# A change to a kernel

A Trainium2 kernel in raw Bass. Each change is traced through the code before it is run; then its result is given, and at the end why.

## The inputs

From the reference program:

~~~python
kernel_name = 'mk_xattn_ffn_d1_seqx_r8_a8bc39'
~~~

The reference program's inputs, by name, type and shape:

~~~text
x: float32 [8, 128, 256]
ctx_2048: float32 [8, 128, 256]
L0_xattn_Wh: float32 [2, 128, 128]
L0_xattn_wg_w: float32 [256, 256]
L0_xattn_wo_w: float32 [256, 256]
L0_xattn_gn_gamma: float32 [256]
L0_xattn_gn_beta: float32 [256]
L0_ffn_gate_w: float32 [64, 256]
L0_ffn_w_gate_up: float32 [64, 352, 256]
L0_ffn_w_down: float32 [64, 256, 176]
L0_ffn_ws_gate_up: float32 [704, 256]
L0_ffn_ws_down: float32 [256, 352]
~~~

## The kernel

This version passes the check below. Parts that the changes do not touch are left out, as marked.

~~~python
import numpy as np
import concourse.bass as bass
from concourse import mybir
from contextlib import ExitStack
B, S, D = 8, 128, 256
N = B * S
H, HD = 2, 128
KD = D // 128
E, F, TOPK = 64, 176, 6
SF = 2 * F
SC = (128, 128, SF - 256)
SW = 128 * len(SC)
LN_EPS, GN_EPS, TOP_EPS = 1e-5, 1e-3, 1e-20
MAXE = N // 128
BLK = MAXE + 1
COLS = (MAXE - 1) * E
EXTRA = (N * TOPK) // 128
TILES = E + EXTRA
ROW = 272
F1, F2 = 128, F - 128
UG = 64
GUW = 2 * F1 + UG + F2
WROW = KD * GUW + D
R = 16
U = R
GRP = 8
XR = 8
YR = 8
NACC = 4
MC = 4
MW = B * D // MC
LOOK_X, LOOK_R = XR - 1, 3
X_HELD = 2
SORTED = B - 2
NEWTON = 2
SEED = float(0x5f3759df - 2 ** 31)
ZROWS = 8
STEPS = B + 5
RETIRE = 60
LATE_ACC = (1, 2, 0)
KEPT = B - 2
P_BANK, V_BANK, SCORE = (2, 3, 6, 7), (4, 5, 0, 2), (3, 6)
X_BANK, W_BANK = (0, 1, 0, 1), (0, 3, 0, 3)
HALF = 4 * S
def program(nc, x, ctxT, Wh, wg, wo, gam, bet, gw, wa, wb, wsg, wsd, cst, out):
    f32, i32, u32 = mybir.dt.float32, mybir.dt.int32, mybir.dt.uint32
    ALU, ACT, AX = mybir.AluOpType, mybir.ActivationFunctionType, mybir.AxisListType
    xs = nc.dram_tensor("x_slots", [E * N, ROW], f32).ap()
    xm = xs[0:128 * E, :].rearrange("(r e) c -> r e c", e=E)
    acc = [out] + [nc.dram_tensor(f"acc_{j}", [N + 128, D], f32).ap() for j in range(1, NACC)]
    lst_d = nc.dram_tensor("tile_list", [128, 2], i32).ap()
    with ExitStack() as ctx:
        def sb(name, shape, dt=f32):
            return ctx.enter_context(nc.sbuf_tensor(name, shape, dt))
        def sem(name):
            return ctx.enter_context(nc.semaphore(name))
        X = sb("X", [128, B, D])
        CT = sb("CT", [128, H, N])
        XN = sb("XN", [128, B, D])
        XNT = sb("XNT", [128, KD, N])
        PT = sb("PT", [128, H, N])
        HX = sb("HX", [128, B, ROW])
        HN, HID, HE, HW = HX[:, :, 0:D], HX[:, :, D], HX[:, :, D + 1:D + 1 + TOPK], HX[:, :, D + 1 + TOPK:D + 1 + 2 * TOPK]
        VXG = sb("VXG", [128, XR * ROW])
        V = VXG[:, 0:H * B * HD].rearrange("p (h b e) -> p h b e", h=H, b=B)
        XG = VXG[:, :].rearrange("p (g c) -> p g c", g=XR)
        XO = HX
        HT = CT
        WR = XN[:, :, :].rearrange("p b d -> p (b d)").rearrange("p (k n) -> p k n", k=KD)
        KEEP = XNT[:, :, :].rearrange("p k n -> p (k n)")[:, 0:(B - KEPT) * SW].rearrange("p (b c n) -> p b c n", b=B - KEPT, c=len(SC))
        SH = sb("SH", [128, KEPT, D])
        YN = PT[:, :, :].rearrange("p h n -> p (h n)").rearrange("p (b d) -> p b d", b=B)
        WH3 = sb("WH3", [128, 3 * H * HD])
        WH, WHT, WW = (WH3[:, j * H * HD:(j + 1) * H * HD].rearrange("p (h e) -> p h e", h=H) for j in range(3))
        WGS = sb("WGS", [128, 2 * KD * D + KD * 2 * SF])
        WGT = WGS[:, 0:KD * D].rearrange("p (k d) -> p k d", k=KD)
        WOT = WGS[:, KD * D:2 * KD * D].rearrange("p (k d) -> p k d", k=KD)
        WSG = WGS[:, 2 * KD * D:].rearrange("p (k f) -> p k f", k=KD)
        GWT = sb("GWT", [128, KD, E])
        WSD = sb("WSD", [128, len(SC), D])
        GAM = sb("GAM", [128, KD])
        BET = sb("BET", [128, KD])
        CST = sb("CST", [128, 512])
        IDN, TRI, MASK = CST[:, 0:128], CST[:, 128:256], CST[:, 256:512]
        ONE = sb("ONE", [128, 128])
        IOE = sb("IOE", [128, BLK * E])
        THR = sb("THR", [128, COLS])
        RANKS = sb("RANKS", [128, BLK * E])
        SPARE = sb("SPARE", [128, 3])
        PM64 = sb("PM64", [128, 1])
        PMIN = sb("PMIN", [128, 1])
        ZERO = sb("ZERO", [128, 512])
        PID = sb("PID", [128, B], i32)
        SHARE = sb("SHARE", [128, 4, TOPK])
        WT = sb("WT", [128, 4])
        SLOT = sb("SLOT", [128, B, TOPK], i32)
        ATB = sb("ATB", [128, 3 * H * S])
        AT, AT0, AT1 = (ATB[:, j * H * S:(j + 1) * H * S].rearrange("p (h s) -> p h s", h=H) for j in range(3))
        VAL = ATB[:, 0:BLK * E]
        DMP = WH3[:, 0:BLK * E]
        NHALF = sb("NHALF", [128, 1])
# ... lines 102 to 104 left out
        STG = sb("STG", [128, B, 6])
        MVG = sb("MVG", [128, B, 2])
        VE1 = sb("VE1", [128, B])
        VEG = sb("VEG", [128, B])
        VE2 = sb("VE2", [128, 1])
        RSG = sb("RSG", [128, B])
        NBG = sb("NBG", [128, B])
# ... lines 112 to 114 left out
        NH = sb("NH", [128, 1])
        NT = sb("NT", [128, 1], i32)
        NA = sb("NA", [128, 1])
        NY = sb("NY", [128, 1])
        ZG = sb("ZG", [128, 2, KD, 128])
        ZT = sb("ZT", [128, 2, KD, 128])
        NM = sb("NM", [128, 1])
        EX = sb("EX", [128, E])
        ZS = sb("ZS", [128, 1])
        TOP = sb("TOP", [128, 8])
        IDX = sb("IDX", [128, 8], u32)
        HP = sb("HP", [128, 8])
        HS = sb("HS", [128, 2, 8])
        TS = sb("TS", [128, 1])
        TD = sb("TD", [128, 1])
        RT = sb("RT", [128, 1])
        OH = sb("OH", [128, 2, TOPK, E])
        XI = OH[:, :, :, :].rearrange("p n j e -> p (n j e)")[:, 0:BLK * E]
        SEL = sb("SEL", [128, TOPK, E])
        RK = sb("RK", [128, TOPK])
        M = sb("M", [128, 2, E])
        MS = sb("MS", [128, B + 1, E])
        WARM = sb("WARM", [128, 1])
        SEX = sb("SEX", [128, SF])
        SSG = sb("SSG", [128, SF])
        SAC = sb("SAC", [128, SF])
        SACT = sb("SACT", [128, len(SC), 128])
        OVF = sb("OVF", [128, COLS])
        PRE = sb("PRE", [128, COLS])
        LE = sb("LE", [128, COLS])
        CNT = sb("CNT", [128, 1])
        LST = sb("LST", [128, 2], i32)
        XIR = sb("XIR", [128, U], i32)
        TT = sb("TT", [1, 2], i32)
        LROW = sb("LROW", [1, 256], i32)
        IDR = sb("IDR", [128, U], i32)
        YS = YN
        XT = sb("XT", [128, 2, KD, 128])
        SG = sb("SG", [128, 2, 2, 128])
        AC = sb("AC", [128, 2, 2, 128])
        WA = sb("WA", [128, R * WROW])
        WB = sb("WB", [128, R * D])
        SUM = [X[:, :, :].rearrange("p b d -> p (b d)"), CT[:, :, :].rearrange("p h n -> p (h n)"),
               XN[:, :, :].rearrange("p b d -> p (b d)"), WGS[:, 0:B * D]]
        ZROW = WA[:, (R - 3) * WROW:(R - 3) * WROW + ZROWS * ROW]
        RANK, ZB, WO, STB, LOGIT, GATE, UP, SDB = range(8)
        PS = ctx.enter_context(nc.psum_tensor("PS", [128, 8, 512], f32))
        ld = {n: sem("ld_" + n) for n in ("ctx0", "ctx1", "wh", "x0", "x1", "idn", "cst", "wg", "wo", "gb", "gw", "wsg", "wsd")}
        s_const, s_init = sem("s_const"), sem("s_init")
        s_wt, s_wtc, s_ww, s_wwc, s_p, s_pc, s_v, s_vc, s_xn, s_xt, s_xta, s_xtd = (
            sem(n) for n in ("s_wt", "s_wtc", "s_ww", "s_wwc", "s_p", "s_pc", "s_v", "s_vc", "s_xn", "s_xt", "s_xta", "s_xtd"))
        s_sc, s_a, s_wr, s_wrc, s_o = (sem(n) for n in ("s_sc", "s_a", "s_wr", "s_wrc", "s_o"))
        s_zt, s_zg, s_z, s_wo, s_x2, s_h, s_ht, s_htc = (
            sem(n) for n in ("s_zt", "s_zg", "s_z", "s_wo", "s_x2", "s_h", "s_ht", "s_htc"))
        s_lg, s_nm, s_ex, s_m, s_rk, s_slot = (sem(n) for n in ("s_lg", "s_nm", "s_ex", "s_m", "s_rk", "s_slot"))
        s_sgu, s_sex, s_sact, s_st, s_stc, s_sd, s_shc = (
            sem(n) for n in ("s_sgu", "s_sex", "s_sact", "s_st", "s_stc", "s_sd", "s_shc"))
        s_v1, s_r1, s_vg, s_rg, s_nb, s_yn, s_v2, s_r2 = (
            sem(n) for n in ("s_v1", "s_r1", "s_vg", "s_rg", "s_nb", "s_yn", "s_v2", "s_r2"))
        s_cnt, s_list, s_lstd, s_lrow = sem("s_cnt"), sem("s_list"), sem("s_lstd"), sem("s_lrow")
        s_tsc, s_ost, s_share = sem("s_tsc"), sem("s_ost"), sem("s_share")
        s_pos = [sem(f"s_pos{p}") for p in range(TOPK)]
        s_xi, s_xinit, s_wbz = sem("s_xi"), sem("s_xinit"), sem("s_wbz")
        s_dve = sem("s_dve")
        s_w = [sem(f"s_w{u}") for u in range(GRP)]
        s_g = [sem(f"s_g{u}") for u in range(XR)]
        s_og = [sem(f"s_og{u}") for u in range(XR)]
        s_acc = [sem(f"s_acc{u}") for u in range(NACC)]
        s_id, s_xr, s_xt2, s_gate, s_gu, s_sg, s_act, s_d, s_y = (
            sem(n) for n in ("m_id", "m_xr", "m_xt", "m_gate", "m_gu", "m_sg", "m_act", "m_d", "m_y"))
        s_fin, s_turn, s_xturn, s_sp = sem("s_fin"), sem("s_turn"), sem("s_xturn"), sem("s_sp")
        s_sum0, s_sum1, s_sum2, s_sum3 = ([sem(f"s_sum{j}_{c}") for c in range(MC)] for j in range(NACC))
        s_sum = sem("s_sum")
        s_mark, s_tail = sem("s_mark"), sem("s_tail")
        block = ctx.enter_context(nc.Block())
        def late_tiles(eng, T, tile, t=E):
            with eng.If(T > t):
                tile(t // U, t % U)
                if t + 1 < TILES - 1:
                    late_tiles(eng, T, tile, t + 1)
        def sums_of(j):
            return acc[j][0:N, :].rearrange("(b p) d -> p b d", p=128)
        def piece(j, c):
            return SUM[j][:, c * MW:(c + 1) * MW]
        def piece_rows(j, c):
            return piece(j, c).rearrange("p (b d) -> p b d", d=D), sums_of(j)[:, c * B // MC:(c + 1) * B // MC, :]
        def home(t):
            return t % NACC if t < RETIRE else LATE_ACC[(t - RETIRE) % len(LATE_ACC)]
        def on_home(t):
            return t // NACC if t < RETIRE else RETIRE // NACC + (t - RETIRE) // len(LATE_ACC)
        def tile_landed(eng, i, n):
            if not isinstance(i, int):
                ge(eng, s_acc[n % NACC], i * (16 * U // NACC) + 16 * (n // NACC + 1))
            elif i * U + n >= 0:
                eng.wait_ge(s_acc[home(i * U + n)], 16 * (on_home(i * U + n) + 1))
        def scattered(eng, K, j):
            if j in LATE_ACC:
                late = (K + (E - RETIRE + len(LATE_ACC) - 1 - LATE_ACC.index(j))) * 43 // 128
                eng.wait_ge(s_acc[j], late * 16 + 16 * (RETIRE // NACC))
            else:
                eng.wait_ge(s_acc[j], 16 * (RETIRE // NACC))
        def sum_in(eng, j, c, landed):
            here, rows = piece_rows(j, c)
            eng.dma_start(here, rows).then_inc(landed[c], 16)
        def ge(eng, s, v):
            if not isinstance(v, int) or v > 0:
                eng.wait_ge(s, v)
        def rows_loaded(eng, i, w):
            if isinstance(i, int) and i * U + w >= E:
                eng.wait_ge(s_og[w % XR], i * (16 * U // XR) + (16 * (w // XR + 1) - 16 * E // XR))
            else:
                eng.wait_ge(s_g[w % XR], i * (16 * U // XR) + 16 * (w // XR + 1))
        def slot_rows(i, w):
            return (XO if isinstance(i, int) and i * U + w >= E else XG)[:, w % XR, :]
        def heads_of(b):
            return PS[:, 4 + b // 2, (b % 2) * D:(b % 2 + 1) * D]
        @block.sync
        def _(sp):
            def x_in(half):
                sp.dma_start(X[:, 4 * half:4 * half + 4, :], x[:, 4 * half:4 * half + 4, :]).then_inc(ld[f"x{half}"], 16)
            def ctx_in(half):
                cols = slice(half * HALF, (half + 1) * HALF)
                sp.dma_start(CT[:, :, cols], ctxT[:, :, cols]).then_inc(ld[f"ctx{half}"], 16)
            sp.dma_start(WH, Wh).then_inc(ld["wh"], 16)
            sp.dma_start(IDN, cst[:, 0:128]).then_inc(ld["idn"], 16)
            ctx_in(0)
            x_in(0)
# ... lines 242 to 256 left out
            def shared_out(s):
                sp.wait_ge(s_shc, s + 1)
                sp.dma_start(acc[1][s * S:(s + 1) * S, :], SH[:, s, :]).then_inc(s_ost, 16)
            def load(u, e):
                big, rest = ((wa[e], wb[e]) if isinstance(e, int) else
                             (wa[bass.ds(e, 1)].rearrange("o p n -> (o p) n"), wb[bass.ds(e, 1)].rearrange("o p n -> (o p) n")))
                sp.dma_start(WA[:, u * WROW:(u + 1) * WROW], big).then_inc(s_w[u % GRP], 16)
                sp.dma_start(WB[0:F2, u * D:(u + 1) * D], rest).then_inc(s_w[u % GRP], 16)
            def load_next(i, u, e):
                sp.wait_ge(s_d, i * U + (u - R + 1))
                sp.sem_inc(s_sp)
                sp.wait_ge(s_w[u % GRP], i * (32 * U // GRP) + 32 * (u // GRP))
                sp.sem_inc(s_sp)
                load(u, e)
            sp.wait_ge(s_wbz, 1)
            for t in range(R):
                if t == R - 3:
                    sp.wait_ge(s_xinit, 17)
                ge(sp, s_w[t % GRP], 32 * (t // GRP))
                load(t, t)
            for j in range(1, NACC):
                first = KEPT if j == 1 else 0
                sp.dma_start(acc[j][first * S:N + 128, :].rearrange("(p r) d -> p r d", p=128),
                             ZERO[:, 0:D].unsqueeze(1).to_broadcast([128, BLK - first, D])).then_inc(s_init, 16)
            for i in range(4 + KEPT):
                if i < B:
                    sp.wait_ge(s_x2, i + 1)
                    sp.dma_start(out[i * S:(i + 1) * S, :], X[:, i, :]).then_inc(s_ost, 16)
                if i >= 5:
                    shared_out(i - 5)
            def x_first(t):
                if t < TOPK:
                    sp.wait_ge(s_pos[TOPK - 1 - t], 32)
                sp.dma_start(XG[:, t, :], xm[:, t, :]).then_inc(s_g[t], 16)
            sp.wait_ge(s_tsc, 16 * TOPK * SORTED)
            for t in range(4):
                x_first(t)
            shared_out(KEPT - 1)
            sp.wait_ge(s_list, 1)
            sp.dma_start(lst_d, LST[:]).then_inc(s_lstd, 16)
            for t in range(4, XR):
                x_first(t)
            sp.wait_ge(s_lstd, 16)
            sp.dma_start(LROW[:], lst_d.rearrange("(o t) c -> o (t c)", o=1)).then_inc(s_lrow, 16)
            T = sp.value_load(TT[0:1, 0:1], min_val=E, max_val=TILES - 1)
            K = sp.value_load(TT[0:1, 1:2], min_val=0, max_val=TILES - 1 - E)
            sp.wait_ge(s_lrow, 16)
            with sp.Fori(1, E // U) as i:
                for u in range(U):
                    load_next(i, u, i * U + u)
            def load_late(i, u):
                e = sp.value_load(LROW[0:1, bass.ds(i * (2 * U) + (2 * u + 1), 1)], min_val=0, max_val=E - 1)
                load_next(i, u, e)
            load_late(E // U, 0)
            late_tiles(sp, T, lambda i, u: load_late(i + (u + 1) // U, (u + 1) % U))
            scattered(sp, K, 3)
            for c in range(MC):
                if c >= 2:
                    sp.wait_ge(s_sum3[c - 2], 16)
                sum_in(sp, 3, c, s_sum3)
            for j, landed in ((2, s_sum2), (0, s_sum0), (1, s_sum1)):
                scattered(sp, K, j)
                for c in range(MC):
                    sum_in(sp, j, c, landed)
            for c in range(MC):
                here, rows = piece_rows(0, c)
                sp.wait_ge(s_sum, c + 1)
                sp.dma_start(rows, here).then_inc(s_fin, 16)
            sp.wait_ge(s_fin, 16 * MC)
        @block.gpsimd
        def _(pool):
            nc.gpsimd.memset(ZERO[:], 0.0).then_inc(s_init, 2)
            nc.gpsimd.memset(ONE[:], 1.0)
            nc.gpsimd.memset(MS[:, 0, :], 0.0)
            nc.gpsimd.memset(NHALF[:], -0.5)
            nc.gpsimd.memset(HP[:], -1.0)
            nc.gpsimd.memset(HX[:, :, D + 1 + 2 * TOPK:ROW], 0.0)
            nc.gpsimd.iota(PID[:], [[S, B]], base=0, channel_multiplier=1)
            nc.gpsimd.iota(RANKS[:], [[128, BLK], [0, E]], base=0, channel_multiplier=1,
                           allow_small_or_imprecise_dtypes=True)
            nc.gpsimd.iota(SPARE[:, 0:1], [[0, 1]], base=N, channel_multiplier=1,
                           allow_small_or_imprecise_dtypes=True)
            nc.gpsimd.iota(SPARE[:, 1:2], [[0, 1]], base=-N, channel_multiplier=-1,
                           allow_small_or_imprecise_dtypes=True)
            nc.gpsimd.iota(SPARE[:, 2:3], [[0, 1]], base=0, channel_multiplier=E,
                           allow_small_or_imprecise_dtypes=True)
            nc.gpsimd.iota(IOE[:], [[0, BLK], [1, E]], base=0, channel_multiplier=0,
                           allow_small_or_imprecise_dtypes=True)
            nc.gpsimd.iota(THR[:], [[128, MAXE - 1], [0, E]], base=128, channel_multiplier=0,
                           allow_small_or_imprecise_dtypes=True)
            nc.gpsimd.iota(PM64[:], [[0, 1]], base=-E, channel_multiplier=1,
                           allow_small_or_imprecise_dtypes=True).then_inc(s_init, 1)
            pool.wait_ge(s_init, 3)
            nc.gpsimd.tensor_scalar(PMIN[:], PM64[:], float(E), float(E), ALU.add, ALU.min).then_inc(s_const, 1)
# ... lines 351 to 356 left out
            def group_scale(g):
                c = slice(2 * g, 2 * g + 2)
                pool.wait_ge(s_vg, g + 1)
                nc.gpsimd.tensor_tensor(RSG[:, c], VEG[:, c], minus_half[:, 0:2], ALU.pow).then_inc(s_rg, 1)
            group_scale(0)
            for i in range(B + 2):
# ... lines 363 to 365 left out
                for j in range(TOPK):
                    if j == 2 and i == 2:
                        group_scale(3)
                    if j == 2 and i < NEWTON:
                        pool.wait_ge(s_v2, i + 1)
                        ge(pool, s_h, i)
                        nc.gpsimd.tensor_tensor(RS2[:], VE2[:], NHALF[:], ALU.pow).then_inc(s_r2, 1)
                    if 0 <= k < SORTED:
                        if j == 0:
                            if k == 0:
                                pool.wait_ge(s_xinit, 17)
                            pool.wait_ge(s_slot, k + 1)
                        pool.indirect_dma_start(xs, bass.IndirectOffsetOnAxis(ap=SLOT[:, k, j:j + 1], axis=0),
                                                HX[:, k, :], None).then_inc(s_tsc, 16)
            def sorted_rows(k, p):
                pool.indirect_dma_start(xs, bass.IndirectOffsetOnAxis(ap=SLOT[:, k, p:p + 1], axis=0),
                                        HX[:, k, :], None).then_inc(s_pos[p], 16)
            pool.wait_ge(s_slot, B - 1)
# ... lines 384 to 391 left out
            def gather(i, w):
                t = i * U
                pool.wait_ge(s_xi, t + (w - E + 1))
                if t + w >= E + XR:
                    pool.wait_ge(s_act, t + (w - XR + 1))
                pool.sem_inc(s_turn)
                pool.indirect_dma_start(XO[:, w % XR, :].bitcast(i32), None, xs.bitcast(i32),
                                        bass.IndirectOffsetOnAxis(ap=XIR[:, w % U:w % U + 1], axis=0)).then_inc(s_og[w % XR], 16)
            def step(i, u):
                t = i * U
                if isinstance(i, int) and i == 0 and u == 0:
                    pool.wait_ge(s_init, 3 + NACC * 16)
                    pool.wait_ge(s_ost, 16 * (B + KEPT))
                if isinstance(i, int) and i == 0 and u == U - XR:
                    pool.wait_ge(s_tsc, 16 * TOPK * SORTED)
                    for p in range(TOPK):
                        pool.wait_ge(s_pos[p], 32)
                if isinstance(i, int) and i == 0 and u >= U - XR:
                    gather(E // U, u - (U - XR))
                pool.wait_ge(s_id, t + (u + 1))
                pool.sem_inc(s_turn)
                pool.wait_ge(s_y, t + (u + 1))
                if isinstance(i, int):
                    j = home(t + u)
                    ge(pool, s_acc[j], 16 * on_home(t + u))
                else:
                    j = u % NACC
                    ge(pool, s_acc[j], i * (16 * U // NACC) + 16 * (u // NACC))
                pool.sem_inc(s_turn)
                pool.indirect_dma_start(acc[j],
                                        bass.IndirectOffsetOnAxis(ap=IDR[:, u:u + 1], axis=0),
                                        YS[:, u % YR, :], None, compute_op=ALU.add).then_inc(s_acc[j], 16)
            for u in range(U):
# ... lines 425 to 428 left out
            for u in range(U):
                step(E // U - 1, u)
            pool.wait_ge(s_list, 1)
            T = pool.value_load(TT[0:1, 0:1], min_val=E, max_val=TILES - 1)
            def late_step(i, u):
                step(i, u)
                if i * U + u + XR < TILES + LOOK_R:
                    with pool.If(T > i * U + (u + XR - LOOK_R)):
                        gather(i, u + XR)
# ... lines 438 to 441 left out
        def _(act):
            def product(j):
                act.wait_ge(s_p, j + 1)
                nc.scalar.copy(PT[:, j % 2, (j // 2) * HALF:(j // 2 + 1) * HALF], PS[:, P_BANK[j], :]).then_inc(s_pc, 1)
            def value(g):
                act.wait_ge(s_v, g + 1)
                nc.scalar.copy(V[:, :, 2 * g:2 * g + 2, :],
                               PS[:, V_BANK[g], :].rearrange("p (h b e) -> p h b e", h=H, b=2)).then_inc(s_vc, 1)
            def relu_gate(g):
                act.wait_ge(s_wr, g + 1)
                nc.scalar.activation(WR[:, g % 2, (g // 2) * HALF:(g // 2 + 1) * HALF], PS[:, W_BANK[g], :],
                                     ACT.Relu).then_inc(s_wrc, 1)
            def normalise(b):
                act.wait_ge(s_nb, b // 2 + 1)
                nc.scalar.activation(YN[:, b, :], heads_of(b), ACT.Identity,
                                     bias=NBG[:, b:b + 1], scale=RSG[:, b:b + 1]).then_inc(s_yn, 1)
            def affine(b):
                act.wait_ge(s_zt, b + 1)
                ge(act, s_z, b - 1)
                for k in range(KD):
                    last = nc.scalar.activation(ZG[:, b % 2, k, :], PS[:, ZB, k * 128:(k + 1) * 128], ACT.Identity,
                                                bias=BET[:, k:k + 1], scale=GAM[:, k:k + 1])
                last.then_inc(s_zg, 1)
            def rows_in(t, w):
                ge(act, s_xr, t + (w + 1))
                ge(act, s_gu, t + (w - 1))
                nc.scalar.copy(XT[:, w % 2, :, :],
                               PS[:, w % 2, 0:256].rearrange("p (k n) -> p k n", k=KD)).then_inc(s_xt2, 1)
            def hidden_shared(s):
                act.wait_ge(s_st, s + 1)
                if s < KEPT:
                    ge(act, s_sd, s)
                nc.scalar.copy(SACT[:] if s < KEPT else KEEP[:, s - KEPT, :, :],
                               PS[:, STB, 0:SW].rearrange("p (c n) -> p c n", c=len(SC))).then_inc(s_stc, 1)
# ... lines 476 to 535 left out
            def x_load(w, e):
                rows = xm[:, e, :] if isinstance(e, int) else xm[:, bass.ds(e, 1), :].rearrange("r o c -> r (o c)")
                act.dma_start(XG[:, w % XR, :], rows).then_inc(s_g[w % XR], 16)
            def silu(t, w):
                act.wait_ge(s_gate, t + (w + 1))
                ge(act, s_act, t + (w - 1))
                nc.scalar.activation(SG[:, w % 2, 0, :], PS[:, 2 + w % 2, 0:128], ACT.Silu)
                nc.scalar.activation(SG[0:F2, w % 2, 1, :], PS[0:F2, 2 + w % 2, 128:256], ACT.Silu).then_inc(s_sg, 1)
            def step(i, u):
                t = i * U
                silu(t, u + 1)
                if isinstance(i, int) and t + u == X_HELD:
                    act.wait_ge(s_tsc, 16 * TOPK * SORTED)
                    for p in range(TOPK):
                        act.wait_ge(s_pos[p], 32)
                    for w in range(XR, u + LOOK_X):
                        x_next(i, w)
                w = u + LOOK_X
                if not isinstance(i, int) or X_HELD + LOOK_X <= t + w < E:
                    x_next(i, w)
                finish_step(i, u)
            def x_next(i, w):
                t = i * U
                ge(act, s_act, t + (w - XR + 1))
                act.sem_inc(s_xturn)
                x_load(w, t + w)
            def late_step(i, u):
                silu(i * U, u + 1)
                finish_step(i, u)
            def finish_step(i, u):
                t = i * U
                rows_in(t, u + LOOK_R)
                act.wait_ge(s_d, t + (u + 1))
                tile_landed(act, i, u - YR)
                act.wait_ge(s_share, t + (u + 1))
                nc.scalar.activation(YS[:, u % YR, :], PS[:, 6 + u % 2, 0:D], ACT.Copy,
                                     scale=WT[:, u % 4:u % 4 + 1]).then_inc(s_y, 1)
# ... lines 573 to 580 left out
            for u in range(U):
                step(E // U - 1, u)
            act.wait_ge(s_list, 1)
            T = act.value_load(TT[0:1, 0:1], min_val=E, max_val=TILES - 1)
            late_tiles(act, T, late_step)
        @block.vector
        def _(dve):
            count = [0]
            def tick(ins):
                count[0] += 1
                ins.then_inc(s_dve, 1)
                return count[0]
            def need(n):
                dve.wait_ge(s_dve, n)
            def link(ins):
                need(tick(ins))
            v = nc.vector
            def x_stats(half):
                c = slice(4 * half, 4 * half + 4)
                dve.wait_ge(ld[f"x{half}"], 16)
                for b in range(4 * half, 4 * half + 4):
                    n = tick(v.bn_stats(ST1[:, b, :], X[:, b, :]))
                need(n)
                for b in range(4 * half, 4 * half + 4):
                    n = tick(v.bn_aggr(MV1[:, b, :], ST1[:, b, :]))
                need(n)
                v.tensor_scalar(VE1[:, c], MV1[:, c, 1], LN_EPS, None, ALU.add).then_inc(s_v1, 1)
# ... lines 608 to 621 left out
            dve.wait_ge(s_sc, 1)
            link(v.scalar_tensor_tensor(AT0, PS[:, SCORE[0]:SCORE[1] + 1:SCORE[1] - SCORE[0], 0:S],
                                        float(np.float32(1.0) / np.sqrt(np.float32(HD))),
                                        MASK.rearrange("p (h s) -> p h s", h=H), ALU.mult, ALU.mult))
            link(v.scalar_tensor_tensor(AT1, AT0, -1.0, AT0, ALU.mult, ALU.max))
            v.tensor_scalar(AT, AT1, 1.0, None, ALU.max).then_inc(s_a, 1)
            def group_stats(g):
                c = slice(2 * g, 2 * g + 2)
                dve.wait_ge(s_o, g + 1)
                for b in (2 * g, 2 * g + 1):
                    n = tick(v.bn_stats(STG[:, b, :], heads_of(b)))
                need(n)
                for b in (2 * g, 2 * g + 1):
                    n = tick(v.bn_aggr(MVG[:, b, :], STG[:, b, :]))
                need(n)
                v.tensor_scalar(VEG[:, c], MVG[:, c, 1], GN_EPS, None, ALU.add).then_inc(s_vg, 1)
            def group_bias(g):
                c = slice(2 * g, 2 * g + 2)
                dve.wait_ge(s_rg, g + 1)
                v.scalar_tensor_tensor(NBG[:, c], MVG[:, c, 0], -1.0, RSG[:, c], ALU.mult, ALU.mult).then_inc(s_nb, 1)
            def h_rows(b):
                if b < NEWTON:
                    dve.wait_ge(s_r2, b + 1)
                v.tensor_scalar(HN[:, b, :], X[:, b, :], MV2[:, 0:1], (RS2 if b < NEWTON else NY)[:, 0:1],
                                ALU.subtract, ALU.mult).then_inc(s_h, 1)
            def seed_shift():
                return tick(v.tensor_scalar(NT[:], NH[:].bitcast(i32), 1, None, ALU.logical_shift_right))
            def seed():
                return tick(v.tensor_scalar(NY[:].bitcast(i32), NT[:], -1.0, SEED, ALU.mult, ALU.add))
            def square():
                return tick(v.scalar_tensor_tensor(NA[:], NY[:], VE2[:, 0:1], NY[:], ALU.mult, ALU.mult))
            def refine():
                return tick(v.scalar_tensor_tensor(NY[:], NA[:], -1.5, NY[:], ALU.add, ALU.mult))
            def mark_rows():
                dve.wait_ge(s_cnt, 1)
                over = tick(v.tensor_tensor(OVF[:].rearrange("p (k e) -> p k e", e=E),
                                            PS[:, LOGIT, 0:E].unsqueeze(1).to_broadcast([128, MAXE - 1, E]),
                                            THR[:].rearrange("p (k e) -> p k e", e=E), ALU.is_gt))
                v.tensor_tensor(VAL.rearrange("p (k e) -> p k e", e=E),
                                PS[:, LOGIT, 0:E].unsqueeze(1).to_broadcast([128, BLK, E]),
                                RANKS[:].rearrange("p (k e) -> p k e", e=E), ALU.is_gt).then_inc(s_mark, 1)
                need(over)
                upto = tick(v.tensor_tensor_scan(PRE[:], OVF[:], ZERO[:, 0:COLS], 0.0, ALU.add, ALU.add))
                dve.wait_ge(s_mark, 1)
                v.tensor_scalar(DMP, VAL, SPARE[:, 1:2], SPARE[:, 0:1], ALU.mult, ALU.add)
                return upto
            def list_tiles(upto):
                need(upto)
                link(v.tensor_scalar(LE[:], PRE[:], PM64[:, 0:1], 0.0, ALU.is_le, ALU.add, accum_out=CNT[:, 0:1]))
                link(v.tensor_tensor(CNT[:], CNT[:], PMIN[:], ALU.add))
                link(v.tensor_copy(LST[:, 0:1], CNT[:]))
                v.tensor_scalar(TT[:, 0:1], PRE[0:1, COLS - 1:COLS], float(E), None, ALU.add)
                v.tensor_copy(TT[:, 1:2], PRE[0:1, COLS - 1:COLS])
                v.tensor_scalar(LST[:, 1:2], LST[:, 0:1], E - 1, None, ALU.bitwise_and).then_inc(s_list, 1)
            def overflow_rows(part):
                if part == 0:
                    n = tick(v.scalar_tensor_tensor(XI.rearrange("p (k e) -> p k e", e=E),
                                                    RANKS[:].rearrange("p (k e) -> p k e", e=E), float(E),
                                                    IOE[:, 0:E].unsqueeze(1).to_broadcast([128, BLK, E]), ALU.mult, ALU.add))
                elif part == 1:
                    n = tick(v.scalar_tensor_tensor(XI, XI, SPARE[:, 2:3], VAL, ALU.subtract, ALU.mult))
                else:
                    n = tick(v.tensor_scalar(XI, XI, SPARE[:, 2:3], None, ALU.add))
                return n
            group_stats(0)
            group_bias(0)
            dve.wait_ge(s_const, 1)
            v.tensor_copy(HID.bitcast(i32), PID[:])
            for i in range(STEPS):
                b, r, k, s = (j if 0 <= j < B else None for j in (i, i - 1, i - 2, i - 3))
                if i in (2, 3):
                    group_bias(i)
                if b is not None:
                    dve.wait_ge(s_zg, b + 1)
                    dve.wait_ge(s_wrc, 2 * (b // 4) + 2)
                    ge(dve, s_wo, b - 1)
                    v.tensor_tensor(ZT[:, b % 2, :, :], ZG[:, b % 2, :, :], WR[:, :, b * S:(b + 1) * S],
                                    ALU.mult).then_inc(s_z, 1)
                if k is not None:
                    dve.wait_ge(s_rk, k + 1)
                    sel = tick(v.tensor_tensor(SEL[:], OH[:, k % 2, :, :],
                                               PS[:, RANK, 0:E].unsqueeze(1).to_broadcast([128, TOPK, E]), ALU.mult))
                    need(sel)
                    link(v.tensor_reduce(RK[:], SEL[:], AX.X, ALU.add))
                    v.scalar_tensor_tensor(SLOT[:, k, :], RK[:], float(E),
                                           HE[:, k, :] if k < SORTED else HS[:, k % 2, 0:TOPK],
# ... lines 708 to 710 left out
                if r is not None:
                    dve.wait_ge(s_lg, r + 1)
                    v.tensor_reduce(NM[:], PS[:, LOGIT, 0:E], AX.X, ALU.max, negate=True).then_inc(s_nm, 1)
                if b is not None:
                    dve.wait_ge(s_wo, b + 1)
# ... lines 716 to 729 left out
                if r is not None:
# ... lines 731 to 735 left out
                    td = tick(v.scalar_tensor_tensor(TD[:], ZS[:], TOP_EPS, TS[:], ALU.mult, ALU.add))
                newton = b is not None and b >= NEWTON
                if newton:
                    need(mv)
# ... lines 740 to 744 left out
                if r is not None:
# ... lines 746 to 750 left out
                    if r >= SORTED:
                        chosen = HS[:, r % 2, 0:TOPK]
                        link(v.max(HS[:, r % 2, :], HP[:]))
                    oh = tick(v.tensor_tensor(OH[:, r % 2, :, :], IOE[:, 0:E].unsqueeze(1).to_broadcast([128, TOPK, E]),
                                              chosen.unsqueeze(2).to_broadcast([128, TOPK, E]), ALU.is_equal))
# ... lines 756 to 782 left out
                if i == 0:
                    group_bias(1)
                if b is not None and b < NEWTON:
                    h_rows(b)
                if s is not None:
# ... lines 788 to 796 left out
            def rows_to(t, w, col, src):
                c = slice(col, col + 1) if isinstance(col, int) else bass.ds(col, 1)
                v.scalar_tensor_tensor(IDR[:, w % U:w % U + 1], src[:, D:D + 1].bitcast(i32), VAL[:, c], DMP[:, c],
                                       ALU.mult, ALU.add).then_inc(s_id, 1)
                ge(dve, s_y, t + (w - 3))
                v.scalar_tensor_tensor(SHARE[:, w % 4, :], src[:, D + 1:D + 1 + TOPK], IOE[:, c],
                                       src[:, D + 1 + TOPK:D + 1 + 2 * TOPK], ALU.is_equal, ALU.mult,
                                       accum_out=WT[:, w % 4:w % 4 + 1]).then_inc(s_share, 1)
            def hidden(t, w):
                dve.wait_ge(s_sg, t + (w + 1))
                dve.wait_ge(s_gu, t + (w + 1))
                ge(dve, s_d, t + (w - 1))
                v.tensor_tensor(AC[:, w % 2, 0, :], SG[:, w % 2, 0, :], PS[:, 4 + w % 2, 0:128], ALU.mult)
                v.tensor_tensor(AC[0:F2, w % 2, 1, :], SG[0:F2, w % 2, 1, :], PS[UG:UG + F2, 2 + w % 2, 128:256],
                                ALU.mult).then_inc(s_act, 1)
            def overflow_index(i, w):
                col = dve.value_load(LROW[0:1, bass.ds(i * (2 * U) + 2 * w, 1)], min_val=0, max_val=BLK * E - 1)
                v.tensor_copy(XIR[:, w % U:w % U + 1], XI[:, bass.ds(col, 1)]).then_inc(s_xi, 1)
            def step(i, u):
                t = i * U
                w = u + 1
                if isinstance(i, int) and i * U + w >= E:
                    col = dve.value_load(LROW[0:1, bass.ds(i * (2 * U) + 2 * w, 1)], min_val=0, max_val=BLK * E - 1)
                else:
                    col = t + w
                rows_loaded(dve, i, w)
                tile_landed(dve, i, w - U)
                src = slot_rows(i, w)
                rows_to(t, w, col, src)
                hidden(t, w)
                if isinstance(i, int) and i >= E // U:
                    overflow_index(i, u + XR)
            dve.wait_ge(s_g[0], 16)
            rows_to(0, 0, 0, XG[:, 0, :])
            hidden(0, 0)
            for u in range(U):
                step(0, u)
                if u in (2, 4, 6):
                    need(overflow_rows((u - 2) // 2))
                if u == U - XR - 1:
                    dve.wait_ge(s_lrow, 16)
                if u >= U - XR - 1 and u < U - 1:
                    overflow_index(0, E + u - (U - XR - 1))
            with dve.Fori(1, E // U - 1) as i:
                for u in range(U):
                    step(i, u)
            for u in range(U - 1):
                step(E // U - 1, u)
            dve.wait_ge(s_list, 1)
            T = dve.value_load(TT[0:1, 0:1], min_val=E, max_val=TILES - 1)
            step(E // U - 1, U - 1)
            late_tiles(dve, T, step)
            def total(j, k, c):
                return v.tensor_tensor(piece(j, c), piece(j, c), piece(k, c), ALU.add)
            for c in range(MC):
                dve.wait_ge(s_sum3[c], 16)
                dve.wait_ge(s_sum2[c], 16)
                n = tick(total(2, 3, c))
            need(n)
            dve.wait_ge(s_tail, B - KEPT)
            need(tick(v.tensor_tensor(piece(2, MC - 1), piece(2, MC - 1), PS[:, 0, 0:MW], ALU.add)))
            for c in range(MC):
                dve.wait_ge(s_sum0[c], 16)
                n = tick(total(0, 2, c))
            need(n)
            for c in range(MC):
                dve.wait_ge(s_sum1[c], 16)
                total(0, 1, c).then_inc(s_sum, 1)
        @block.tensor
        def _(pe):
            mm, tr = nc.tensor.matmul, nc.tensor.transpose
            def x_rows(g):
                pe.wait_ge(s_xn, 2 * g + 2)
                if g >= 2:
                    pe.wait_ge(s_xta, g - 1)
                for k in range(KD):
                    for b in range(2):
                        last = tr(PS[:, X_BANK[g], (k * 2 + b) * 128:(k * 2 + b + 1) * 128],
                                  XN[:, 2 * g + b, k * 128:(k + 1) * 128], IDN)
                last.then_inc(s_xt, 1)
            def warm(n):
                mm(PS[:, 7, 0:n], ZERO[:, 0:128], ZERO[:, 0:n], start=True, stop=True)
            def product(j):
                mm(PS[:, P_BANK[j], :], WW[:, j % 2, :], CT[:, j % 2, (j // 2) * HALF:(j // 2 + 1) * HALF],
                   start=True, stop=True).then_inc(s_p, 1)
            def value(g):
                for h in range(H):
                    for b in range(2):
                        last = mm(PS[:, V_BANK[g], (h * 2 + b) * 128:(h * 2 + b + 1) * 128],
                                  CT[:, h, (2 * g + b) * S:(2 * g + b + 1) * S], WH[:, h, :], start=True, stop=True)
                last.then_inc(s_v, 1)
            def scores(half):
                for h in range(H):
                    for b in range(4 * half, 4 * half + 4):
                        last = mm(PS[:, SCORE[h], 0:S], PT[:, h, b * S:(b + 1) * S],
                                  XNT[:, h, b * S:(b + 1) * S], start=(b == 0), stop=(b == B - 1))
                return last
            def gate(g):
                if g >= 2:
                    pe.wait_ge(s_wrc, g - 1)
                for k in range(KD):
                    last = mm(PS[:, W_BANK[g], :], WGT[:, k, (g % 2) * 128:(g % 2 + 1) * 128],
                              XNT[:, k, (g // 2) * HALF:(g // 2 + 1) * HALF], start=(k == 0), stop=(k == KD - 1))
                last.then_inc(s_wr, 1)
            def attend(g):
                for h in range(H):
                    last = mm(PS[:, 4 + g, :].rearrange("p (b h e) -> p b h e", b=2, h=H)[:, :, h, :], AT[:, h, :],
                              V[:, h, 2 * g:2 * g + 2, :], start=True, stop=True)
                last.then_inc(s_o, 1)
            def z_rows(b):
                pe.wait_ge(s_yn, b + 1)
                ge(pe, s_zg, b)
                for k in range(KD):
                    last = tr(PS[:, ZB, k * 128:(k + 1) * 128], YN[:, b, k * 128:(k + 1) * 128], IDN)
                last.then_inc(s_zt, 1)
            def rows(i, w):
                t = i * U
                rows_loaded(pe, i, w)
                ge(pe, s_xt2, t + (w - 1))
                for k in range(KD):
                    last = tr(PS[:, w % 2, k * 128:(k + 1) * 128], slot_rows(i, w)[:, k * 128:(k + 1) * 128], IDN)
                last.then_inc(s_xr, 1)
            def turn_shared(s):
                pe.wait_ge(s_sact, s + 1)
                ge(pe, s_stc, s)
                if s == 0:
                    pe.wait_ge(s_wrc, 4)
                for c, n in enumerate(SC):
                    last = tr(PS[0:n, STB, c * 128:(c + 1) * 128], SAC[:, c * 128:c * 128 + n], IDN)
                last.then_inc(s_st, 1)
            pe.wait_ge(s_init, 2)
            warm(512)
            pe.wait_ge(ld["wh"], 16)
            pe.wait_ge(ld["idn"], 16)
            for h in range(H):
                last = tr(PS[:, 0, h * 128:(h + 1) * 128], WH[:, h, :], IDN)
            last.then_inc(s_wt, 1)
            warm(128)
            pe.wait_ge(s_wtc, 1)
            for h in range(H):
                last = mm(PS[:, 1, h * 128:(h + 1) * 128], WHT[:, h, :], WHT[:, h, :], start=True, stop=True)
            last.then_inc(s_ww, 1)
            pe.wait_ge(ld["ctx0"], 16)
            value(0)
            pe.wait_ge(s_wwc, 1)
            product(0)
            product(1)
            value(1)
            pe.wait_ge(ld["ctx1"], 16)
# ... lines 946 to 969 left out
            for i in range(STEPS):
                if 0 <= i - 2 < B:
# ... lines 972 to 977 left out
                    ge(pe, s_slot, k)
                    mm(PS[:, RANK, 0:E], TRI, M[:, k % 2, :], start=True, stop=False)
                    mm(PS[:, RANK, 0:E], ONE[:], MS[:, k, :], start=False, stop=True).then_inc(s_rk, 1)
                    if k == B - 1:
                        mm(PS[:, LOGIT, 0:E], ONE[:], MS[:, B, :], start=True, stop=True).then_inc(s_cnt, 1)
                if 0 <= i - 1 < B:
                    r = i - 1
# ... lines 985 to 988 left out
                    for k in range(KD):
                        last = tr(PS[:, LOGIT, 256 + k * 128:256 + (k + 1) * 128], HN[:, r, k * 128:(k + 1) * 128], IDN)
                    last.then_inc(s_ht, 1)
                if 0 <= i - 4 < B - 1:
                    turn_shared(i - 4)
                if i < B:
                    pe.wait_ge(s_z, i + 1)
                    ge(pe, s_x2, i)
                    for k in range(KD):
                        last = mm(PS[:, WO, 0:D], ZT[:, i % 2, k, :], WOT[:, k, :], start=(k == 0), stop=(k == KD - 1))
                    last.then_inc(s_wo, 1)
                if 0 <= i - 1 < B:
# ... lines 1001 to 1004 left out
                    for k in range(KD):
                        last = mm(PS[:, LOGIT, 0:E], HT[:, k, r * S:(r + 1) * S], GWT[:, k, :],
                                  start=(k == 0), stop=(k == KD - 1))
                    last.then_inc(s_lg, 1)
# ... lines 1009 to 1015 left out
                if 0 <= i - 3 < B:
# ... lines 1017 to 1021 left out
                    for g in range(2):
                        for k in range(KD):
                            last = mm(PS[:, GATE + g, 0:SF], HT[:, k, s * S:(s + 1) * S], WSG[:, k, g * SF:(g + 1) * SF],
                                      start=(k == 0), stop=(k == KD - 1))
                    last.then_inc(s_sgu, 1)
                if 0 <= i - 4 < KEPT:
# ... lines 1028 to 1033 left out
                    for c, n in enumerate(SC):
                        last = mm(PS[:, SDB, 0:D], SACT[0:n, c, :], WSD[0:n, c, :], start=(c == 0), stop=(c == len(SC) - 1))
                    last.then_inc(s_sd, 1)
            def gate_up(i, w):
# ... lines 1038 to 1041 left out
                for c, (at, n) in enumerate(((0, F1), (F1, UG + F2), (F1 + UG + F2, F1))):
                    for k in range(KD):
                        base = w % R * WROW + k * GUW + at
                        last = mm(PS[0:n, (4 if c == 2 else 2) + w % 2, c % 2 * 128:(c % 2 + 1) * 128], WA[:, base:base + n], XT[:, w % 2, k, :],
                                  start=(k == 0), stop=(k == KD - 1))
                    if c == 1:
                        last.then_inc(s_gate, 1)
                last.then_inc(s_gu, 1)
            def step(i, u):
                t = i * U
                gate_up(i, u + 1)
                rows(i, u + LOOK_R)
                pe.wait_ge(s_act, t + (u + 1))
                ge(pe, s_y, t + (u - 1))
                mm(PS[:, 6 + u % 2, 0:D], AC[:, u % 2, 0, :], WA[:, u * WROW + KD * GUW:(u + 1) * WROW], start=True, stop=False)
                mm(PS[:, 6 + u % 2, 0:D], AC[:, u % 2, 1, :], WB[:, u * D:(u + 1) * D],
                   start=False, stop=True).then_inc(s_d, 1)
            rows(0, 0)
            rows(0, 1)
# ... lines 1061 to 1065 left out
            for u in range(U):
                step(0, u)
            pe.wait_ge(s_list, 1)
            T = pe.value_load(TT[0:1, 0:1], min_val=E, max_val=TILES - 1)
            with pe.Fori(1, E // U - 1) as i:
# ... lines 1071 to 1076 left out
            for m in range(B - KEPT):
                for c, n in enumerate(SC):
                    last = mm(PS[:, 0, m * D:(m + 1) * D], KEEP[0:n, m, c, :], WSD[0:n, c, :],
                              start=(c == 0), stop=(c == len(SC) - 1))
                last.then_inc(s_tail, 1)
def shape_constants():
    f = np.float32
    gam = (1.0 - 2.0 ** (-5.0 - np.arange(H, dtype=f))).astype(f)
    idx = np.arange(S, dtype=f)
    expo = idx[None, :] - idx[:, None]
    d = np.where(expo[None] <= 0, gam[:, None, None] ** expo[None], f(0)).astype(f)
    d = (d / np.sqrt(d.sum(axis=-1, dtype=f))[:, None, :]).astype(f)
    mask_t = d.transpose(2, 0, 1).reshape(S, H * S)
    tri = np.triu(np.ones((128, 128), f), 1)
    return np.ascontiguousarray(np.concatenate([np.eye(128, dtype=f), tri, mask_t], axis=1), dtype=f)
def kernel(**inputs):
# ... lines 1093 to 1118 left out
    args = [nc.dram_tensor("in_" + k, v.shape, f32, kind="ExternalInput").ap() for k, v in arrays.items()]
    out = nc.dram_tensor("out_rows", (N + 128, D), f32, kind="ExternalOutput").ap()
# ... lines 1121 to 1124 left out
~~~

## The check

Each version is built for the chip and then run in the instruction-level simulator with its race detector on. The run must end, and the outputs must be finite and agree with the reference within bounds. A version can fail by a data race, a semaphore race, a deadlock, NaN or inf, wrong values, a read of memory that it has not written, or a refusal by the build. The simulator fills memory that was never written with NaN and refuses most reads of bytes that still belong to an earlier tile.

## Change 1, to the kernel above

~~~diff
--- before.py
+++ after.py
@@ -31,6 +31,7 @@
 MW = B * D // MC
 LOOK_X, LOOK_R = XR - 1, 3
 X_HELD = 2
+LIST_W = 6
 SORTED = B - 2
 NEWTON = 2
 SEED = float(0x5f3759df - 2 ** 31)
@@ -48,7 +49,6 @@
     xs = nc.dram_tensor("x_slots", [E * N, ROW], f32).ap()
     xm = xs[0:128 * E, :].rearrange("(r e) c -> r e c", e=E)
     acc = [out] + [nc.dram_tensor(f"acc_{j}", [N + 128, D], f32).ap() for j in range(1, NACC)]
-    lst_d = nc.dram_tensor("tile_list", [128, 2], i32).ap()
     with ExitStack() as ctx:
         def sb(name, shape, dt=f32):
             return ctx.enter_context(nc.sbuf_tensor(name, shape, dt))
@@ -144,6 +144,7 @@
         LE = sb("LE", [128, COLS])
         CNT = sb("CNT", [128, 1])
         LST = sb("LST", [128, 2], i32)
+        LSF = sb("LSF", [128, 2])
         XIR = sb("XIR", [128, U], i32)
         TT = sb("TT", [1, 2], i32)
         LROW = sb("LROW", [1, 256], i32)
@@ -171,7 +172,7 @@
             sem(n) for n in ("s_sgu", "s_sex", "s_sact", "s_st", "s_stc", "s_sd", "s_shc"))
         s_v1, s_r1, s_vg, s_rg, s_nb, s_yn, s_v2, s_r2 = (
             sem(n) for n in ("s_v1", "s_r1", "s_vg", "s_rg", "s_nb", "s_yn", "s_v2", "s_r2"))
-        s_cnt, s_list, s_lstd, s_lrow = sem("s_cnt"), sem("s_list"), sem("s_lstd"), sem("s_lrow")
+        s_cnt, s_list, s_lturn, s_lrow = sem("s_cnt"), sem("s_list"), sem("s_lturn"), sem("s_lrow")
         s_tsc, s_ost, s_share = sem("s_tsc"), sem("s_ost"), sem("s_share")
         s_pos = [sem(f"s_pos{p}") for p in range(TOPK)]
         s_xi, s_xinit, s_wbz = sem("s_xi"), sem("s_xinit"), sem("s_wbz")
@@ -292,21 +293,18 @@
             for t in range(4):
                 x_first(t)
             shared_out(KEPT - 1)
-            sp.wait_ge(s_list, 1)
-            sp.dma_start(lst_d, LST[:]).then_inc(s_lstd, 16)
             for t in range(4, XR):
                 x_first(t)
-            sp.wait_ge(s_lstd, 16)
-            sp.dma_start(LROW[:], lst_d.rearrange("(o t) c -> o (t c)", o=1)).then_inc(s_lrow, 16)
+            sp.wait_ge(s_list, 1)
             T = sp.value_load(TT[0:1, 0:1], min_val=E, max_val=TILES - 1)
             K = sp.value_load(TT[0:1, 1:2], min_val=0, max_val=TILES - 1 - E)
-            sp.wait_ge(s_lrow, 16)
             with sp.Fori(1, E // U) as i:
                 for u in range(U):
                     load_next(i, u, i * U + u)
             def load_late(i, u):
                 e = sp.value_load(LROW[0:1, bass.ds(i * (2 * U) + (2 * u + 1), 1)], min_val=0, max_val=E - 1)
                 load_next(i, u, e)
+            sp.wait_ge(s_lrow, 1)
             load_late(E // U, 0)
             late_tiles(sp, T, lambda i, u: load_late(i + (u + 1) // U, (u + 1) % U))
             scattered(sp, K, 3)
@@ -672,7 +670,12 @@
                 link(v.tensor_copy(LST[:, 0:1], CNT[:]))
                 v.tensor_scalar(TT[:, 0:1], PRE[0:1, COLS - 1:COLS], float(E), None, ALU.add)
                 v.tensor_copy(TT[:, 1:2], PRE[0:1, COLS - 1:COLS])
-                v.tensor_scalar(LST[:, 1:2], LST[:, 0:1], E - 1, None, ALU.bitwise_and).then_inc(s_list, 1)
+                link(v.tensor_scalar(LST[:, 1:2], LST[:, 0:1], E - 1, None, ALU.bitwise_and))
+                v.tensor_copy(LSF[:], LST[:]).then_inc(s_list, 1)
+            def list_row():
+                dve.wait_ge(s_lturn, 1)
+                v.tensor_copy(LROW[:].rearrange("o (t c) -> o c t", c=2),
+                              PS[0:1, LIST_W % 2, 256:512].rearrange("o (c t) -> o c t", c=2)).then_inc(s_lrow, 1)
             def overflow_rows(part):
                 if part == 0:
                     n = tick(v.scalar_tensor_tensor(XI.rearrange("p (k e) -> p k e", e=E),
@@ -833,8 +836,10 @@
                 step(0, u)
                 if u in (2, 4, 6):
                     need(overflow_rows((u - 2) // 2))
+                if u == LIST_W - 2:
+                    list_row()
                 if u == U - XR - 1:
-                    dve.wait_ge(s_lrow, 16)
+                    dve.wait_ge(s_lrow, 1)
                 if u >= U - XR - 1 and u < U - 1:
                     overflow_index(0, E + u - (U - XR - 1))
             with dve.Fori(1, E // U - 1) as i:
@@ -913,6 +918,13 @@
                 t = i * U
                 rows_loaded(pe, i, w)
                 ge(pe, s_xt2, t + (w - 1))
+                if isinstance(i, int) and t + w == LIST_W:
+                    pe.wait_ge(s_list, 1)
+                    for c in range(2):
+                        last = mm(PS[0:1, w % 2, 256 + c * 128:256 + (c + 1) * 128], LSF[:, c:c + 1], IDN, start=True, stop=True)
+                    last.then_inc(s_lturn, 1)
+                if isinstance(i, int) and t + w == LIST_W + 2:
+                    pe.wait_ge(s_lrow, 1)
                 for k in range(KD):
                     last = tr(PS[:, w % 2, k * 128:(k + 1) * 128], slot_rows(i, w)[:, k * 128:(k + 1) * 128], IDN)
                 last.then_inc(s_xr, 1)
~~~

### Trace

1. The hunks in order.
 - `LIST_W = 6` is added.
 - The DRAM tensor `lst_d` goes.
 - `LSF`, [128, 2] f32 in SBUF, is added.
 - Semaphore `s_lstd` becomes `s_lturn`, so the semaphore count is unchanged.
 - sync: both list DMAs go, with the waits on `s_lstd` and on `s_lrow` 16. `s_list` is now waited after `x_first(4..7)`, and `s_lrow` 1 before `load_late`.
 - vector, `list_tiles`: the bitwise_and is linked, and a copy `LST` to `LSF` carries `s_list`.
 - vector, `list_row`: reads PS[0:1, bank 0, 256:512], writes `LROW`, increments `s_lrow` by 1.
 - vector loop: `list_row()` after u == 4, and the wait at u == 7 becomes 1.
 - tensor, `rows`: two matmuls at w = 6 into bank 0, and a wait on `s_lrow` at w = 8.

2. Operands. `LSF[:, c:c+1]` is K=128, M=1 and `IDN` is K=128, N=128, so each output is [1,128] fp32 at partition 0. Columns 256:384 and 384:512 stay in one 2 KiB bank. Since `lhsT.T @ I` is the column as a row, PS[0, 256+c*128+t] = LST[t, c]. Vector may read PSUM and write an SBUF int32 tensor. All operands are legal.

3. Layout. The removed DMA put entry (t, c) at `LROW[2t+c]`. The new output view "o (t c) -> o c t" has c step 1 and t step 2, shape [1,2,128]. The source view "o (c t) -> o c t" has c step 128 and t step 1. Trip c=0, t=64 goes to LROW[128], and c=1, t=127 goes to LROW[255]. The readers use `i*(2*U) + 2*w` for the column and `+1` for the expert, so the meaning holds.

4. Values. Column indices are bounded by BLK*E-1 = 575 and experts by 63. They are exact in fp32, times 1.0 plus zeros, and exact back to int32. All 128 rows of `LST` are written, because `CNT` covers every partition. No NaN enters the sum over K.

5. Same-engine order in `list_tiles`. `LST[:, 1:2]` is now linked, meaning a tick and a wait, before `v.tensor_copy(LSF[:], LST[:])` reads it. `LST[:, 0:1]` was linked earlier. The `TT` copies precede the new link in Vector's strict FIFO, and `s_list` still comes after them, so the `value_load` of `TT` on each engine stays covered.

6. When does tensor reach w = 6? `step(0, u)` calls `rows(0, u+3)`, so at u = 3. The int guard admits i = 0. For i = 3, t = 48 and no w matches. In the Fori i is not an int. So there is exactly one issue, one `s_lturn` increment and one `s_lrow` increment. The calls of `list_tiles` are in left-out Vector lines; the Vector text printed from `rows_to` on has none, so they come before the tile loop. `s_list` therefore does not depend on tensor's tile work.

7. Do the list matmuls hit bank 0 while it is still read? Before them comes `ge(pe, s_xt2, t + (w - 1))` with value 5, so the scalar copies of rows 0 to 4 are done. Row 4 was the last bank 0 user. The start=True matmuls clear bits in bank 0, quadrant 0, but no accumulation is open there. The `tr` calls for row 6 follow into columns 0:256 and leave 256:512 untouched.

8. Is there a bank collision between vector's `list_row` and tensor's row 6 transposes? `s_lturn` alone fires before those transposes, and the Trainium skill's PSUM page says that two engines on one bank and quadrant collide even at disjoint columns. So another edge is needed. `list_row()` comes after `step(0, 4)`, whose `hidden(0, 5)` waits `s_gu` >= 6, that is gate_up(5). Tensor issues gate_up(5) at step u = 4, after `rows(0, 6)` of step u = 3. The skill states that matmuls start and complete in program order, so the row 6 transposes have ended.

9. The same question against scalar's read of bank 0 columns 0:256 for row 6. That is `rows_in(t, u + LOOK_R)` in scalar's step u = 3. `hidden(0, 5)` also waits `s_sg` >= 6, which is silu(5), issued at the start of scalar's step u = 4. Scalar's queue is strict FIFO, so the row 6 copy came earlier and completes earlier. It is clear of the vector read.

10. The next bank 0 writer is `rows(0, 8)` at tensor u = 5. It now waits `pe.wait_ge(s_lrow, 1)` before its transposes, and scalar's row 8 copy waits on those. Row 7 uses bank 1. The gate and down products use banks 2 to 7. Nothing else touches bank 0 meanwhile.

11. Could that wait close a cycle? Tensor at u = 5 needs vector past `list_row`. Vector there needs `s_gu` 6 (tensor u = 4), `s_sg` 6 (scalar u = 4), `s_d` >= 4 for w = 5 (down of tile 3) and `s_y` >= 2. Scalar's silu(5) needs `s_act` >= 4 and gate 5; its preceding output of tile 3 needs down 3, `s_share` 4 and `s_xr` for row 6. All of these come from tensor steps up to 4 and vector steps up to 3. Vector's `overflow_rows(1)` at u = 4 waits only on its own tick. Pool's scatters do not need the list for these tiles. No cycle forms.

12. Removed sync waits. The `s_list` wait stood before `x_first(4..7)`. Those reads of `xm` need the scatters: `s_tsc` is waited before, and t = 0..5 collects `s_pos[5]` down to `s_pos[0]`, so t = 6 and 7 are covered too. The slots overlay `V`, last read by `attend`. Every head goes through `s_o` and normalising before its rows can be scattered, so the chain ends before `s_tsc` and `s_pos` fill.

13. Sync now enters its Fori without `s_lrow`. The body `load_next(i, u, i * U + u)` uses no `LROW`, and its waits on `s_d` and `s_w` protect WA and WB. The first `LROW` read is in `load_late`, behind `sp.wait_ge(s_lrow, 1)`. Vector's first read is at u = 7 behind its own wait of 1, after `list_row` at u = 4. No printed wait still asks for `s_lrow` 16 or names `s_lstd`.

14. Space: the large SBUF tensors sum to about 205 KB of about 212,800 bytes, the small ones add roughly 2 KB, and `LSF` adds 8 bytes. More than 5 KiB remains.

15. Weighing. No fault was found. The riskiest new access is vector's bank 0 read beside the row 6 transposes and copy. It is closed by `dve.wait_ge(s_gu, t + (w + 1))` and the `s_sg` wait in `hidden(0, 5)`, and on the later side by `pe.wait_ge(s_lrow, 1)`. The version is expected to pass.

Verdict before the run: it passes the check (chance of passing: 88 in 100).

### Result

The version passed the check. It also gave the right result on a Trainium2 chip.

## Why change 1 passed

A near version deadlocked:

~~~text
DeadlockException: Deadlock detected!
simulate(): machine quiescent with 9 timeline(s) still parked — deadlock:
  Core 0: PE waits for DVE, DVE waits for ACT, ACT waits for PE.
  The program has branches, so an instruction said to be still to come may never run.
  Core 0: PE is stuck at I-9208 (Matmult, kernel.py:929): s_lrow (Sem164) is 0 and must be >= 1. DVE I-5841 (TensorCopy, kernel.py:677) would add 1, but comes 5 instructions after I-5835, where DVE is stuck.
[cut]
~~~

From that version to this one:

~~~diff
--- before.py
+++ after.py
@@ -837,5 +837,5 @@
                 if u in (2, 4, 6):
                     need(overflow_rows((u - 2) // 2))
-                if u == LIST_W:
+                if u == LIST_W - 2:
                     list_row()
                 if u == U - XR - 1:
~~~

The new access is the vector engine's read of bank 0 in `list_row()`. It must come after tensor's row 6 transposes and scalar's row 6 copy, yet before tensor's `pe.wait_ge(s_lrow, 1)` ahead of row 8.

After `step(0, 4)` both hold. `hidden(0, 5)` waits for `s_gu` and `s_sg` to reach 6, which puts the row 6 accesses behind it. Tensor supplies `gate_up(i, u + 1)` for w = 5 at u = 4, before it reaches `rows(0, 8)` at u = 5.

The deciding rule comes from the code: each engine runs its stream in order, so the increment of `s_lrow` may not stand behind work that needs tensor past that wait. `if u == LIST_W - 2:` satisfies it.

The near version used `if u == LIST_W:`. The message shows PE stuck with `s_lrow` 0, and DVE I-5841, the `list_row` copy, 5 instructions after I-5835. Vector first had to finish `step(0, 6)`, whose `hidden(0, 7)` waits for `s_sg` 8. Scalar issues silu(7) only at u = 6, after `rows_in` of row 8 at u = 5, which waits for `s_xr` 9 from the transposes that PE holds back. This is likely the DVE, ACT, PE cycle; the message does not name the semaphores of the DVE and ACT waits.

The trace in hindsight. The forecast was right. Step 11 decided it: at `list_row` vector needs only tensor and scalar work up to u = 4. Steps 8 to 10 close the bank 0 collision on both sides. 

Step 6 placed `list_tiles` ahead of the tile loop although its call is left out, and step 11 could not see the left-out start of `gate_up`; the clean simulator run settles that no deadlock follows there. Step 14 recounts: the large printed tensors make 204,928 bytes; left-out declarations are not in that sum, and the build accepted the space.

The chip run gave the right result.

To carry over. When a handoff between engines is inserted into a software-pipelined loop, write down for the waiting engine its trip and for the incrementing engine every wait that precedes the increment, and check that none needs work the waiting engine issues after its wait. For a PSUM bank shared this way, also check that the read comes after every other engine's earlier access to the bank.
